# A change to a kernel

A Trainium2 kernel in raw Bass. Each change is traced through the code before it is run; then its result is given, and at the end why.

## The inputs

From the reference program:

~~~python
kernel_name = 'mk_xattn_ffn_d1_seqx_r4_0a30d2'
~~~

The reference program's inputs, by name, type and shape:

~~~text
x: float32 [128, 128, 256]
ctx_1024: float32 [128, 128, 256]
L0_xattn_wq: float32 [256, 256]
L0_xattn_wk: float32 [256, 256]
L0_xattn_wv: float32 [256, 256]
L0_xattn_wo: float32 [256, 256]
L0_ffn_W_in: float32 [256, 1024]
L0_ffn_b_in: float32 [1024]
L0_ffn_W_out: float32 [1024, 256]
L0_ffn_b_out: float32 [256]
~~~

## The kernel

This version passes the check below. Parts that the changes do not touch are left out, as marked.

~~~python
from contextlib import ExitStack
import concourse.bass as bass
from concourse import mybir
ALU = mybir.AluOpType
ACT = mybir.ActivationFunctionType
F32 = mybir.dt.float32
F16 = mybir.dt.float16
I16 = mybir.dt.int16
I32 = mybir.dt.int32
U32 = mybir.dt.uint32
AX_X = mybir.AxisListType.X
AX_XY = mybir.AxisListType.XY
RMAX = bass.bass_isa.ReduceOp.max
P = 128
HD = 16
NH = P // HD
NF = P // 2
KTOP = 4
UNROLL = 8
PEELED = 8
LAST = 5
INT16 = 32767.0
INT8 = 127.0
TINY = 1e-8
EPS = 1e-5
OUT_AFTER = (2, 4, 6, 7)
C_DFT = 0
C_INV = C_DFT + P
C_ID = C_INV
C_MASK = C_ID + P
C_IOTA = C_MASK + P
C_LOW = C_IOTA + HD
C_KEEP = C_LOW + 1
C_ALL = C_KEEP + 3
W_UP = 64.0
Q_DOWN = 2.0 ** -16
G_UP = P / 2.0
CORR_UP = W_UP * Q_DOWN * G_UP
# ... lines 39 to 67 left out
def xattn_ffn_kernel(nc, x, ctx_in, ctx_turned, wq, wk, wv, wo, w_in, b_in, w_out, b_out, table, inv_table, out, x1_dram):
    B, L, D = x.shape
    FF = w_in.shape[0]
    DC = D // P
    FC = FF // P
    PAIRS = B // 2
    QUADS = B // 4
# ... lines 75 to 80 left out
    with ExitStack() as ctx:
        def sb(name, shape, dt):
            return ctx.enter_context(nc.sbuf_tensor(name, shape, dt))
        def sem(name):
            return ctx.enter_context(nc.semaphore(name))
# ... lines 86 to 114 left out
        ARENA = 14700
        arena = sb("arena", [P, ARENA], F32)
        at = [0]
        def cut(n, words, shape):
            a = at[0]
            at[0] += n * words
            assert at[0] <= ARENA
            return [arena[:, a + k * words:a + (k + 1) * words].rearrange(shape[0], **shape[1]) for k in range(n)]
        PAIR = ("p (b d) -> p b d", dict(b=2))
        FOUR = ("p (c b l) -> p c b l", dict(c=2, b=2))
        xin = cut(UNROLL, 512, PAIR)
        cin = cut(2, 512, PAIR)
        cturn = cut(1, 512, ("p (c k) -> p c k", dict(c=2)))[0]
        xn = cut(1, 512, PAIR)[0]
        x1 = cut(1, 512, PAIR)[0]
        xn1 = cut(1, 512, PAIR)[0]
        FREQ = ("p (c r k) -> p c r k", dict(c=2, r=2))
        cf = cut(1, 512, FREQ)[0]
        HALVES = ("p (s k) -> p s k", dict(s=2))
        fx16 = cut(1, 512, HALVES)[0].bitcast(F16).rearrange("p s (c r k) -> p s c r k", c=2, r=2)
        qs = cut(1, 768, ("p (r e) -> p r e", dict(r=3)))[0]
        prod = cut(1, 1024, ("p (k r e) -> p k r e", dict(k=2, r=2)))[0]
        csum = prod[:, :, 0, :]
        cs16 = cut(1, 512, HALVES)[0].bitcast(F16).rearrange("p s (k e) -> p s k e", k=2)
        ct16 = cut(1, 512, HALVES)[0].bitcast(F16).rearrange("p s (c k) -> p s c k", c=2)
        vt = cut(2, 512, FOUR)
        mt = cut(1, 512, FOUR)[0]
        ot16 = cut(1, 512, HALVES)[0].bitcast(F16).rearrange("p s (c b l) -> p s c b l", c=2, b=2)
        SMALL = ("p (g k) -> p g k", dict(g=4))
        top = cut(2, 32, SMALL)
        lag = [v.bitcast(U32) for v in cut(2, 32, SMALL)]
        ex = cut(2, 16, SMALL)
        head_dim = cut(1, 16, SMALL)[0]
        head_dim_i = head_dim.bitcast(I32)
        shift = cut(1, 16, SMALL)[0]
        ssum = cut(1, 4, ("p (g k) -> p g k", dict(g=4)))[0]
        rsum = cut(1, 4, ("p (g k) -> p g k", dict(g=4)))[0]
        hot = cut(1, 256, ("p (g r k) -> p g r k", dict(g=4, r=HD)))[0]
        wsel = cut(1, 256, ("p (g r k) -> p g r k", dict(g=4, r=HD)))[0]
        wmix = cut(1, 64, ("p (g r) -> p g r", dict(g=4)))[0]
        wrep = cut(1, 512, ("p (g r h) -> p g r h", dict(g=4, r=HD)))[0]
        st1 = cut(1, 12, PAIR)[0]
        st2 = cut(1, 12, PAIR)[0]
        mv1 = cut(2, 4, PAIR)
        mv2 = cut(2, 4, PAIR)
        rs1 = cut(2, 2, ("p (b d) -> p b d", dict(b=2)))
        rs2 = cut(2, 2, ("p (b d) -> p b d", dict(b=2)))
        nm1 = cut(2, 2, ("p (b d) -> p b d", dict(b=2)))
        nm2 = cut(2, 2, ("p (b d) -> p b d", dict(b=2)))
        half = cut(1, 2, ("p (b d) -> p b d", dict(b=2)))[0]
        raw = xnt[:, :, :, :, :].rearrange("p n c b l -> p (n c b l)")[:, PAIRS * 512 - 9728:PAIRS * 512]
        w_in_raw = raw[:, 0:2048].rearrange("p (c d) -> p c d", c=FC)
# ... lines 167 to 175 left out
        gbuf = [v.bitcast(F16).rearrange("p (s f t) -> p s f t", s=2, f=FC)
                for v in cut(2, FC * 512, ("p (k) -> p k", {}))]
        yq = cut(1, 2048, ("p (m b d) -> p m b d", dict(m=2, b=4)))[0]
        bank = [ctx.enter_context(nc.psum_tensor(f"bank{n}", [P, 512], F32)) for n in range(8)]
        four = lambda n: bank[n][:, :].rearrange("p (c b l) -> p c b l", c=2, b=2)
        freq = lambda n: bank[n][:, :].rearrange("p (c r b f) -> p c r b f", c=2, r=2, b=2)
        pair = lambda n: bank[n][:, :].rearrange("p (b d) -> p b d", b=2)
        names = """const_in direct_in weights_in w_in_loaded ffn_in w_in_rounded w_in_back w_in_ready
# ... lines 184 to 190 left out
        S = {n: sem("s_" + n) for n in names}
# ... lines 192 to 197 left out
        def wait(eng, s, n):
            if isinstance(n, int) and n <= 0:
                return
            eng.wait_ge(s, n)
        def upto(n):
            return min(n, PAIRS) if isinstance(n, int) else n
        s_passed = sem("s_passed")
        def wait_apart(eng, s, n):
            eng.wait_ge(s, n)
            if not isinstance(n, int):
                eng.sem_inc(s_passed, 1)
        def steps(eng, step, last=LAST):
            for t in range(PEELED):
                step(t, t % UNROLL)
            with eng.Fori(PEELED // UNROLL, PAIRS // UNROLL) as j:
                for k in range(UNROLL):
                    step(j * UNROLL + k, k)
            for t in range(PAIRS, PAIRS + last):
                step(t, t % UNROLL)
        def active(t, lagged):
            if isinstance(t, int):
                return 0 <= t - lagged < PAIRS
            return True
        def landed(t, n):
            return 16 * (t // 2 + 1) if isinstance(t, int) else (t - n % 2) * 8 + 16
        block = ctx.enter_context(nc.Block())
        @block.sync
        def _(sp):
# ... lines 226 to 228 left out
            def rows(v, p):
                if isinstance(p, int):
                    return v[p]
                names = "abcde"[:len(v.shape) - 1]
                return v[(bass.ds(p, 1),) + (slice(None),) * (len(v.shape) - 1)].rearrange(
                    f"n {' '.join(names)} -> (n {names[0]}) {' '.join(names[1:])}")
            def load_x(t, n):
                wait(sp, S["x1_done"], t - (UNROLL - 1))
                sp.dma_start(xin[n], rows(x_v, t)).then_inc(s_x_in[n], 16)
            def load_context(t, n):
                wait(sp, S["front_cf"], t - 1)
                sp.dma_start(cin[n % 2], rows(c_v, t)).then_inc(s_c_in[n % 2], 16)
            def load_turned(p):
                wait(sp, S["ct_ready"], p)
                sp.dma_start(cturn, rows(ctx_turned, p)).then_inc(s_t_in, 16)
# ... lines 244 to 249 left out
            load_x(1, 1)
            load_context(1, 1)
            sp.dma_start(b_in_sb[:, :], b_in.rearrange("(c p) -> p c", p=P), allow_slow_non_contiguous=True).then_inc(S["ffn_in"], 16)
            sp.dma_start(b_out_sb[:, :], b_out.rearrange("(a n) -> a n", a=1).broadcast_to([P, D])).then_inc(S["ffn_in"], 16)
            def step(t, n):
                if active(t, 0) and not (isinstance(t, int) and t < 2):
                    load_x(t, n)
                if active(t, 1) and not (isinstance(t, int) and t < 3):
                    load_context(t - 1, n - 1)
                if active(t, 2):
                    load_turned(t - 2)
                if active(t, LAST + 1):
                    p = t - (LAST + 1)
                    wait(sp, S["x1_done"], p + 1)
                    sp.dma_start(rows(x1_v, p), x1).then_inc(s_x1_st, 16)
            steps(sp, step, LAST + 1)
            sp.wait_ge(s_x1_st, 16 * PAIRS)
            sp.wait_ge(S["rstd2"], PAIRS)
            sp.wait_ge(S["xnt_out"], PAIRS)
            def load_x1(q, m):
                wait(sp, s_out[m], 16 * ((q - m) // 2) if isinstance(q, int) else (q - m) * 8)
                sp.dma_start(yq[:, m, :, :], rows(x1_q, q)).then_inc(s_x1_ld[m], 16)
            def store(q, m):
                wait(sp, S["c_out"], q + 1)
                sp.dma_start(rows(out_q, q), yq[:, m, :, :]).then_inc(s_out[m], 16)
# ... lines 275 to 285 left out
        def _(pe):
            pe.wait_ge(S["const_in"], 16)
            pe.wait_ge(S["w_in_rounded"], 1)
            for f in range(FC):
                for c in range(DC):
                    last = nc.tensor.transpose(bank[f][:, c * P:(c + 1) * P], w_in_qt[:, f, c * P:(c + 1) * P], ident)
                last.then_inc(S["w_in_back"], 1)
            pe.wait_ge(S["direct_in"], 32)
            pe.wait_ge(S["w_split"], 1)
            pe.wait_ge(S["w_in_ready"], 2)
            PARTS = ((0, 0), (1, 0), (0, 1))
            def dft_context(p, n):
                m = n % 2
                wait(pe, s_c_in[m], landed(p, n))
                wait(pe, S["cf_out"], p)
                for c in range(DC):
                    for b in range(2):
                        last = nc.tensor.matmul(freq(1)[:, c, :, b, :], cin[m][:, b, c * P:(c + 1) * P], dft, start=True, stop=True)
                last.then_inc(S["front_cf"], 1)
            def dft_norm(p, n):
                m = n % 2
                wait(pe, S["ln1"], p + 1)
                wait(pe, S["fx_low"], p)
                for c in range(DC):
                    for b in range(2):
                        last = nc.tensor.matmul(freq(2)[:, c, :, b, :], xn[:, b, c * P:(c + 1) * P], dft, start=True, stop=True)
                last.then_inc(S["front_fx"], 1)
            def project_k(p):
                wait(pe, S["cf_out"], p + 1)
                wait(pe, S["terms_done"], p)
                for r in range(2):
                    for c in range(DC):
                        last = nc.tensor.matmul(bank[3][:, r * D:(r + 1) * D], cf[:, c, r, :], wk32[:, c, :],
                                                start=c == 0, stop=c == DC - 1)
                last.then_inc(S["k_done"], 1)
            def project_q(p):
                wait(pe, S["fx_low"], p + 1)
                wait(pe, S["q_patched"], p)
                for r in range(2):
                    for c in range(DC):
                        for n, (i, j) in enumerate(PARTS):
                            last = nc.tensor.matmul(bank[4][:, r * D:(r + 1) * D], fx16[:, i, c, r, :], w16[:, j, 0, c, :],
                                                    start=c == 0 and n == 0, stop=c == DC - 1 and n == 2)
                last.then_inc(S["q_done"], 1)
            def project_v(p, n):
                wait(pe, S["ct_ready"], p + 1)
                wait(pe, S["vt_out"], p)
                for e in range(DC):
                    for c in range(DC):
                        for k, (i, j) in enumerate(PARTS):
                            last = nc.tensor.matmul(bank[6][:, e * D:(e + 1) * D], w16[:, j, 1, c, e * P:(e + 1) * P],
                                                    ct16[:, i, c, :], start=c == 0 and k == 0, stop=c == DC - 1 and k == 2)
                last.then_inc(S["v_done"], 1)
            def mixing(p):
                wait(pe, S["wrep_done"], p + 1)
                wait(pe, S["x1_done"], p)
                for c in range(DC):
                    for b in range(2):
                        last = nc.tensor.transpose(four(0)[:, c, b, :], wrep[:, 2 * c + b, :, :].rearrange("p r h -> p (r h)"), ident)
                last.then_inc(S["mt_done"], 1)
            def turn_ln2(p, n):
                wait(pe, S["xn1_done"], p + 1)
                wait(pe, S["ot_low"], upto(p + 2))
                for c in range(DC):
                    for b in range(2):
                        last = nc.tensor.transpose(four(7)[:, c, b, :], xn1[:, b, c * P:(c + 1) * P], ident)
                last.then_inc(S["xnt_done"], 1)
            def attend(p, n):
                wait(pe, S["mt_out"], p + 1)
                wait(pe, S["vt_out"], p + 1)
                wait(pe, S["xnt_out"], p - 1)
                for c in range(DC):
                    for b in range(2):
                        last = nc.tensor.matmul(four(7)[:, c, b, :], vt[n % 2][:, c, b, :], mt[:, c, b, :], start=True, stop=True)
                last.then_inc(S["ot_done"], 1)
            def project_out(p):
                wait(pe, S["ot_low"], p + 1)
                wait(pe, S["mt_out"], p + 1)
                for b in range(2):
                    for c in range(DC):
                        for n, (i, j) in enumerate(PARTS):
                            last = nc.tensor.matmul(pair(0)[:, b, :], ot16[:, i, c, b, :], w16[:, j, 2, c, :],
                                                    start=c == 0 and n == 0, stop=c == DC - 1 and n == 2)
                last.then_inc(S["y_done"], 1)
            def inverse(p):
                wait(pe, S["cs_ready"], p + 1)
                wait(pe, S["top_done"], p)
                for e in range(DC):
                    for k in range(2):
                        for n, (i, j) in enumerate(PARTS):
                            last = nc.tensor.matmul(bank[5][:, e * D:(e + 1) * D], cs16[:, i, k, e * P:(e + 1) * P],
                                                    inv16[:, j, k, :], start=k == 0 and n == 0, stop=k == 1 and n == 2)
                last.then_inc(S["inv_done"], 1)
            def step(t, n):
                if active(t, 1):
                    dft_context(t - 1, n - 1)
                    dft_norm(t - 1, n - 1)
                if active(t, 4):
                    mixing(t - 4)
                if active(t, 3):
                    project_v(t - 3, n - 3)
                if active(t, 1):
                    project_q(t - 1)
                if active(t, 4):
                    attend(t - 4, n - 4)
                if active(t, 2):
                    inverse(t - 2)
                if active(t, 1):
                    project_k(t - 1)
                if active(t, 4):
                    project_out(t - 4)
                if active(t, 5):
                    turn_ln2(t - 5, n - 5)
            steps(pe, step)
            pe.wait_ge(S["top_done"], PAIRS)
            pe.wait_ge(S["x1_done"], PAIRS)
            pe.wait_ge(S["xnt_out"], PAIRS)
            def hidden(q, f, b):
                for s in range(2):
                    for c in range(DC):
                        rhs = xq[:, bass.ds(q, 1), s, c, :].rearrange("p q t -> p (q t)")
                        last = nc.tensor.matmul(bank[b][:, :], win16[:, c, f * P:(f + 1) * P], rhs,
                                                start=s == 0 and c == 0, stop=s == 1 and c == DC - 1)
                return last
# ... lines 410 to 415 left out
            def output(q, m, tchunk):
                wait(pe, S["c_out"], q)
                for f in range(FC):
                    wait(pe, S["c_lo"], q * FC + (f + 1))
                    for s in range(2):
                        last = nc.tensor.matmul(bank[4 + tchunk][:, 0:D], gbuf[m][:, s, f, tchunk * P:(tchunk + 1) * P],
                                                wout16[:, f, :], start=f == 0 and s == 0, stop=f == FC - 1 and s == 1)
                last.then_inc(S["c_y"], 1)
            def quad(q, m, has_hidden, has_output):
                for f in range(FC):
                    if has_hidden:
                        wait(pe, S["c_gelu"], q * FC + (f - 3))
                        hidden(q, f, f % 4).then_inc(S["c_mm"], 1)
                    if has_output and f in OUT_AFTER:
                        output(q - 1, 1 - m, OUT_AFTER.index(f))
# ... lines 431 to 437 left out
        def _(act):
            def copy(dst, src, done):
                nc.scalar.activation(dst, src, ACT.Copy).then_inc(S[done], 1)
            act.wait_ge(S["weights_in"], 48)
            nc.scalar.activation(w16[:, 0], w_attn_raw, ACT.Copy, scale=W_UP).then_inc(S["w_high"], 1)
            for f in range(FC // 2):
                act.wait_ge(S["w_in_back"], f + 1)
# ... lines 445 to 447 left out
            def normalize(dst, src, rs, nm, done):
                for b in range(2):
                    last = nc.scalar.activation(dst[:, b, :], src[:, b, :], ACT.Identity, bias=nm[:, b, :], scale=rs[:, b, :])
                last.then_inc(S[done], 1)
            def step(t, n):
                if active(t, 3):
                    p, m = t - 3, (n - 3) % 2
                    act.wait_ge(S["shift_done"], p + 1)
                    wait(act, S["w16_done"], p - 1)
                    nc.scalar.activation(ex[m], shift, ACT.Exp, scale=1.0 / CORR_UP).then_inc(S["exp_done"], 1)
                if active(t, 1):
                    p = t - 1
                    act.wait_ge(S["front_cf"], p + 1)
                    wait(act, S["k_done"], p)
                    copy(cf.rearrange("p c r k -> p (c r k)"), bank[1][:, :], "cf_out")
                    act.wait_ge(S["front_fx"], p + 1)
                    wait(act, S["q_done"], p)
                    copy(fx16[:, 0].rearrange("p c r k -> p (c r k)"), bank[2][:, :], "fx_out")
                if active(t, 2):
                    p = t - 2
                    act.wait_ge(S["sums_done"], p + 1)
                    wait(act, S["inv_done"], p)
                    copy(cs16[:, 0], csum, "sum_high")
                if active(t, 3):
                    p, m = t - 3, (n - 3) % 2
                    act.wait_ge(S["v_done"], p + 1)
                    wait(act, S["ot_done"], p - 1)
                    nc.scalar.activation(vt[m].rearrange("p c b l -> p (c b l)"), bank[6][:, :], ACT.Copy, scale=1.0 / W_UP).then_inc(S["vt_out"], 1)
                if active(t, 1):
                    p = t - 1
                    act.wait_ge(S["q_done"], p + 1)
                    wait(act, S["terms_done"], p)
                    nc.scalar.activation(qs[:, 0, :], bank[4][:, 0:D], ACT.Copy, scale=Q_DOWN)
                    nc.scalar.activation(qs[:, 1, :], bank[4][:, D:2 * D], ACT.Copy, scale=keep)
                    nc.scalar.activation(qs[:, 2, :], bank[4][:, 0:D], ACT.Copy, scale=minus_keep).then_inc(S["q_out"], 1)
                if active(t, 4):
                    p = t - 4
                    act.wait_ge(S["ot_done"], p + 1)
                    wait(act, S["y_done"], p)
                    copy(ot16[:, 0].rearrange("p c b l -> p (c b l)"), bank[7][:, :], "ot_out")
                if active(t, 2):
                    p, m = t - 2, n % 2
                    wait(act, s_t_in, p * 16 + 16)
                    wait(act, S["v_done"], p)
                    copy(ct16[:, 0], cturn, "ct_high")
                if active(t, 5):
                    p, m = t - 5, (n - 5) % 2
                    act.wait_ge(S["rstd2"], p + 1)
                    wait(act, S["xmax_part"], p)
                    wait(act, S["xnt_done"], p)
                    normalize(xn1, x1, rs2[m], nm2[m], "xn1_done")
                if active(t, 3):
                    p = t - 3
                    act.wait_ge(S["w16_done"], p + 1)
                    wait(act, S["mt_done"], p)
                    copy(wrep, wmix.unsqueeze(3).broadcast_to([P, 4, HD, NH]), "wrep_done")
                if active(t, 0):
                    act.wait_ge(S["rstd1"], t + 1)
                    wait(act, S["front_fx"], t)
                    normalize(xn, xin[n], rs1[n % 2], nm1[n % 2], "ln1")
                if active(t, 5):
                    p = t - 5
                    act.wait_ge(S["xnt_done"], p + 1)
                    dst = xnt[:, p, :, :, :] if isinstance(p, int) else xnt[:, bass.ds(p, 1), :, :, :].rearrange("p n c b l -> p (n c) b l")
                    copy(dst, four(7), "xnt_out")
            steps(act, step)
            act.wait_ge(S["x_scale"], 1)
            def gelu(dst, b, f, done):
                nc.scalar.activation(dst, bank[b][:, :], ACT.Gelu, bias=b_in_sb[:, f:f + 1],
                                     scale=z_scale[:, f:f + 1]).then_inc(S[done], 1)
            act.nop().then_inc(S["b_gelu"], FC)
            def first(q):
                for f in range(FC):
                    act.wait_ge(S["b_mm"], q * FC + (f + 1))
                    act.wait_ge(S["b_max"], q * FC + (f + 1))
                    gelu(hid[f % 4], f, f, "b_gelu")
# ... lines 524 to 527 left out
            def quad(q):
                for f in range(FC):
                    act.wait_ge(S["c_mm"], q * FC + (f + 1))
                    wait(act, S["c_hq"], q * FC + (f - 3))
                    gelu(hid[f % 4], f % 4, f, "c_gelu")
# ... lines 533 to 536 left out
        def _(pool):
            pool.wait_ge(S["wo_chain"], 1)
            nc.gpsimd.partition_all_reduce(wo_top, wo_part, P, RMAX).then_inc(S["wtop_all"], 1)
            pool.wait_ge(S["w_in_ready"], 2)
            nc.gpsimd.memset(half, -0.5).then_inc(S["half_ready"], 1)
            pool.wait_ge(S["half_ready"], 1)
            def rstd(p, m, mv, rs, nm, stats, chain, taken, done):
                pool.wait_ge(S[stats], p + 1)
                wait_apart(pool, S[stats], p + 1)
                if not isinstance(p, int) or p > 1:
                    wait_apart(pool, S[taken], p - 1)
                nc.gpsimd.tensor_scalar(nm[m], mv[m][:, :, 0:1], -1.0, None, ALU.mult)
                nc.gpsimd.tensor_scalar(rs[m], mv[m][:, :, 1:2], EPS, None, ALU.add).then_inc(S[chain], 1)
                pool.wait_ge(S[chain], p * 2 + 1)
                nc.gpsimd.tensor_tensor(rs[m], rs[m], half, ALU.pow).then_inc(S[chain], 1)
                pool.wait_ge(S[chain], p * 2 + 2)
                nc.gpsimd.tensor_tensor(nm[m], nm[m], rs[m], ALU.mult).then_inc(S[done], 1)
            def step(t, n):
                if active(t, 5):
                    rstd(t - 5, (n - 5) % 2, mv2, rs2, nm2, "ln2_stats", "p2", "xn1_done", "rstd2")
                if active(t, 2):
                    p = t - 2
                    pool.wait_ge(S["sum_high"], p + 1)
                    nc.gpsimd.tensor_tensor(cs16[:, 1], csum, cs16[:, 0], ALU.subtract).then_inc(S["cs_ready"], 1)
                if active(t, 0):
                    rstd(t, n % 2, mv1, rs1, nm1, "ln1_stats", "p1", "ln1", "rstd1")
                if active(t, 2):
                    p, m = t - 2, n % 2
                    pool.wait_ge(S["ct_high"], p + 1)
                    nc.gpsimd.tensor_tensor(ct16[:, 1], cturn, ct16[:, 0], ALU.subtract).then_inc(S["ct_ready"], 1)
                if active(t, 1):
                    p = t - 1
                    pool.wait_ge(S["terms_done"], p + 1)
                    wait(pool, S["cs_ready"], p)
                    nc.gpsimd.tensor_tensor(csum, prod[:, :, 0, :], prod[:, :, 1, :], ALU.add).then_inc(S["sums_done"], 1)
            steps(pool, step)
            pool.wait_ge(S["sc_chain"], 1)
            nc.gpsimd.partition_all_reduce(x_amax, xm_part, P, RMAX).then_inc(S["xmax_all"], 1)
            pool.wait_ge(S["hmax_part"], 1)
            nc.gpsimd.partition_all_reduce(h_amax, hm_part, P, RMAX).then_inc(S["hmax_all"], 1)
            def bias(q, m):
                wait(pool, s_x1_ld[m], 16 * ((q - m) // 2 + 1) if isinstance(q, int) else (q - m) * 8 + 16)
                nc.gpsimd.tensor_tensor(yq[:, m, :, :], yq[:, m, :, :], b_out_sb[:, :].unsqueeze(1).broadcast_to([P, 4, D]),
                                        ALU.add).then_inc(S["c_x1b"], 1)
            with pool.Fori(0, QUADS // 2) as i:
                bias(i * 2, 0)
                bias(i * 2 + 1, 1)
        @block.vector
        def _(dve):
            V = nc.vector
            chain = [0]
            def link(ins):
                chain[0] += 1
                ins.then_inc(S["w_chain"], 1)
                dve.wait_ge(S["w_chain"], chain[0])
            def round_rows(raw, top_, up, ints):
                link(V.tensor_reduce(top_[:, :], raw, AX_X, ALU.max, apply_absolute_value=True))
                link(V.tensor_scalar(top_[:, :], top_[:, :], TINY, None, ALU.max))
                link(V.reciprocal(up[:, :], top_[:, :]))
                link(V.tensor_scalar(up[:, :], up[:, :], INT8, None, ALU.mult))
                link(V.tensor_tensor(ints, raw, up[:, :].unsqueeze(2).broadcast_to([P, FC, D]), ALU.mult))
            dve.wait_ge(S["w_in_loaded"], 16)
            round_rows(w_in_raw, win_max, win_up, w_in_i)
            V.tensor_copy(w_in_qt, w_in_i).then_inc(S["w_in_rounded"], 1)
            dve.wait_ge(S["w_high"], 1)
            flat = lambda v: v.rearrange("p w c n -> p (w c n)")
            V.scalar_tensor_tensor(flat(w16[:, 1]), flat(w_attn_raw), W_UP, flat(w16[:, 0]), ALU.mult, ALU.subtract).then_inc(S["w_split"], 1)
            dve.wait_ge(S["ffn_in"], 48)
            round_rows(w_out_raw, wout_max, wout_up, w_out_i)
            V.tensor_copy(wout16[:, :, :], w_out_i)
            V.tensor_reduce(wo_part, wout_max[:, :], AX_X, ALU.max).then_inc(S["wo_chain"], 1)
            for f in range(FC // 2, FC):
                dve.wait_ge(S["w_in_back"], f + 1)
                last = V.tensor_copy(win16[:, :, f * P:(f + 1) * P], bank[f][:, 0:D].rearrange("p (c e) -> p c e", c=DC))
            last.then_inc(S["w_in_ready"], 1)
            dve.wait_ge(S["wtop_all"], 1)
            link(V.reciprocal(wo_topr, wo_top))
            link(V.tensor_scalar(wout_rel[:, :], wout_max[:, :], wo_topr, None, ALU.mult))
            dve.wait_ge(S["w_in_ready"], 2)
            def norm1(t, n):
                m = n % 2
                wait(dve, s_x_in[n], 16 * (t // UNROLL + 1) if isinstance(t, int) else (t - n) * (16 // UNROLL) + 16)
                wait(dve, S["ln1_stats"], t)
                for b in range(2):
                    last = V.bn_stats(st1[:, b, :], xin[n][:, b, :])
                last.then_inc(S["ln_chain"], 1)
                wait_apart(dve, S["ln_chain"], t + 1)
                if not isinstance(t, int) or t > 1:
                    wait_apart(dve, S["rstd1"], t - 1)
                for b in range(2):
                    last = V.bn_aggr(mv1[m][:, b, :], st1[:, b, :])
                last.then_inc(S["ln1_stats"], 1)
            def select(p, n):
                m = n % 2
                dve.wait_ge(S["hd_done"], p + 1)
                V.tensor_tensor(hot, cst[:, C_IOTA:C_IOTA + HD].unsqueeze(1).unsqueeze(3).broadcast_to([P, 4, HD, KTOP]),
                                head_dim_i.unsqueeze(2).broadcast_to([P, 4, HD, KTOP]), ALU.is_equal).then_inc(S["w_chain"], 1)
                dve.wait_ge(S["exp_done"], p + 1)
                V.tensor_reduce(ssum[:, :, 0:1], ex[m], AX_X, ALU.add).then_inc(S["w_chain"], 1)
                dve.wait_ge(S["w_chain"], p * 5 + (base + 1))
                V.tensor_tensor(wsel, hot, ex[m].unsqueeze(2).broadcast_to([P, 4, HD, KTOP]), ALU.mult).then_inc(S["w_chain"], 1)
                dve.wait_ge(S["w_chain"], p * 5 + (base + 2))
                V.reciprocal(rsum[:, :, 0:1], ssum[:, :, 0:1]).then_inc(S["w_chain"], 1)
                dve.wait_ge(S["w_chain"], p * 5 + (base + 3))
                wait(dve, S["wrep_done"], p)
                V.tensor_reduce(wmix, wsel, AX_X, ALU.add).then_inc(S["w_chain"], 1)
                dve.wait_ge(S["w_chain"], p * 5 + (base + 5))
                V.tensor_tensor(wmix, wmix, rsum[:, :, 0:1].broadcast_to([P, 4, HD]), ALU.mult).then_inc(S["w16_done"], 1)
            def mix_out(p):
                dve.wait_ge(S["mt_done"], p + 1)
                wait(dve, S["ot_done"], p)
                V.tensor_tensor(mt.rearrange("p c b l -> p (c b) l"), four(0).rearrange("p c b l -> p (c b) l"),
                                mask.unsqueeze(1).broadcast_to([P, 4, P]), ALU.mult).then_inc(S["mt_out"], 1)
            def take_low(dst, src, high, ready, done, p):
                dve.wait_ge(S[ready], p + 1)
                V.tensor_tensor(dst, src, high, ALU.subtract).then_inc(S[done], 1)
            def products(p):
                dve.wait_ge(S["q_out"], p + 1)
                V.scalar_tensor_tensor(qs[:, 2, :], bank[4][:, D:2 * D], drop, qs[:, 2, :], ALU.mult, ALU.add).then_inc(S["q_patched"], 1)
                dve.wait_ge(S["k_done"], p + 1)
                wait(dve, S["cs_ready"], p)
                ps = bank[3][:, :].rearrange("p (r e) -> p r e", r=2)
                V.tensor_tensor(prod[:, 0, :, :], qs[:, 0:2, :], ps, ALU.mult)
                dve.wait_ge(S["q_patched"], p + 1)
                V.tensor_tensor(prod[:, 1, :, :], qs[:, 1:3, :], ps, ALU.mult).then_inc(S["terms_done"], 1)
            def residual(p, n):
                m = n % 2
                dve.wait_ge(S["y_done"], p + 1)
                wait(dve, s_x1_st, p * 16)
                wait(dve, S["xn1_done"], p)
                V.scalar_tensor_tensor(x1, pair(0), 1.0 / W_UP, xin[n], ALU.mult, ALU.add).then_inc(S["x1_done"], 1)
                dve.wait_ge(S["x1_done"], p + 1)
                wait(dve, S["ln2_stats"], p)
                for b in range(2):
                    last = V.bn_stats(st2[:, b, :], x1[:, b, :])
                last.then_inc(S["x_chain"], 1)
                wait_apart(dve, S["x_chain"], p + 1)
                if not isinstance(p, int) or p > 1:
                    wait_apart(dve, S["rstd2"], p - 1)
                for b in range(2):
                    last = V.bn_aggr(mv2[m][:, b, :], st2[:, b, :])
                last.then_inc(S["ln2_stats"], 1)
            def magnitude(p, n):
                wait_apart(dve, S["xn1_done"], p + 1)
                V.tensor_reduce(xmax[:, bass.ds(p, 1)], xn1, AX_XY, ALU.max, apply_absolute_value=True).then_inc(S["xmax_part"], 1)
            def top_lags(p, n):
                m = n % 2
                wait_apart(dve, S["inv_done"], p + 1)
                for g in range(4):
                    last = V.max(top[m][:, g, :], four(5)[:, g // 2, g % 2, :])
                last.then_inc(S["sc_top"], 1)
                dve.wait_ge(S["sc_top"], p * 2 + 1)
                wait(dve, S["exp_done"], p)
                V.tensor_tensor(shift, top[m][:, :, 0:KTOP], top[m][:, :, 0:1].broadcast_to([P, 4, KTOP]), ALU.subtract).then_inc(S["shift_done"], 1)
                for g in range(4):
                    last = V.max_index(lag[m][:, g, :], top[m][:, g, :], four(5)[:, g // 2, g % 2, :])
                last.then_inc(S["top_done"], 1)
                dve.wait_ge(S["top_done"], p + 1)
                V.scalar_tensor_tensor(head_dim_i, lag[m][:, :, 0:KTOP], -1.0, low.unsqueeze(1).broadcast_to([P, 4, KTOP]),
                                       ALU.mult, ALU.add).then_inc(S["sc_top"], 1)
                dve.wait_ge(S["sc_top"], p * 2 + 2)
                V.tensor_scalar(head_dim_i, head_dim_i, HD - 1, None, ALU.bitwise_and).then_inc(S["hd_done"], 1)
            base = chain[0]
            def step(t, n):
                if active(t, 5):
                    residual(t - 5, (n - 5) % UNROLL)
                if active(t, 1):
                    take_low(fx16[:, 1].rearrange("p c r k -> p (c r k)"), bank[2][:, :],
                        fx16[:, 0].rearrange("p c r k -> p (c r k)"), "fx_out", "fx_low", t - 1)
                if active(t, 4):
                    mix_out(t - 4)
                if active(t, 3):
                    select(t - 3, n - 3)
                if active(t, 0):
                    norm1(t, n)
                if active(t, 4):
                    take_low(ot16[:, 1].rearrange("p c b l -> p (c b l)"), bank[7][:, :],
                        ot16[:, 0].rearrange("p c b l -> p (c b l)"), "ot_out", "ot_low", t - 4)
                if active(t, 2):
                    top_lags(t - 2, n - 2)
                if active(t, 1):
                    products(t - 1)
                if active(t, 5):
                    magnitude(t - 5, n - 5)
            steps(dve, step)
            sc = [0]
            def then(ins):
                sc[0] += 1
                ins.then_inc(S["sc_chain"], 1)
                dve.wait_ge(S["sc_chain"], sc[0])
            dve.wait_ge(S["xmax_part"], PAIRS)
            then(V.tensor_reduce(xm_part, xmax[:, :], AX_X, ALU.max))
            dve.wait_ge(S["xmax_all"], 1)
            then(V.tensor_scalar(x_amax, x_amax, TINY, None, ALU.max))
            then(V.reciprocal(x_up, x_amax))
            then(V.tensor_scalar(x_up, x_up, INT16, None, ALU.mult))
            then(V.tensor_scalar(z_scale[:, :], win_max[:, :], x_amax, 1.0 / INT8, ALU.mult, ALU.mult))
            V.tensor_scalar(z_scale[:, :], z_scale[:, :], 1.0 / INT16, None, ALU.mult).then_inc(S["x_scale"], 1)
            def round_x(q):
                src = xnt[:, bass.ds(q * 2, 2), :, :, :].rearrange("p n c b l -> p c n (b l)")
                wait(dve, S["xlo_done"], q)
                V.tensor_scalar(xi, src, x_up, None, ALU.mult).then_inc(S["xi_done"], 1)
                dve.wait_ge(S["xi_done"], q + 1)
                V.tensor_copy(xq[:, bass.ds(q, 1), 0, :, :].rearrange("p q c t -> p (q c t)"),
                              xi.rearrange("p c n t -> p (c n t)")).then_inc(S["xhi_done"], 1)
                dve.wait_ge(S["xhi_done"], q + 1)
                V.tensor_tensor(xq[:, bass.ds(q, 1), 1, :, :].rearrange("p q c t -> p (q c t)"),
                                xi.rearrange("p c n t -> p (c n t)"),
                                xq[:, bass.ds(q, 1), 0, :, :].rearrange("p q c t -> p (q c t)"),
                                ALU.subtract).then_inc(S["xlo_done"], 1)
            dve.wait_ge(S["xnt_out"], PAIRS)
            round_x(0)
            V.engine_nop().then_inc(S["b_max"], 4)
            def largest(q):
                for f in range(FC):
                    dve.wait_ge(S["b_gelu"], q * FC + (f + 1 + FC))
                    V.tensor_reduce(hmax[:, bass.ds(q, 1), f], hid[f % 4], AX_X, ALU.max, apply_absolute_value=True).then_inc(S["b_max"], 1)
            with dve.Fori(0, QUADS - 1) as q:
                round_x(q + 1)
# ... lines 756 to 763 left out
            then(V.tensor_scalar(y_scale, y_scale, 1.0 / INT16, None, ALU.mult))
            V.tensor_scalar(h_up, h_up, INT16, None, ALU.mult).then_inc(S["h_scale"], 1)
            dve.wait_ge(S["h_scale"], 1)
            def round_h(q, m):
                for f in range(FC):
                    dve.wait_ge(S["c_gelu"], q * FC + (f + 1))
                    V.tensor_scalar(hq[f % 2], hid[f % 4], h_up, None, ALU.mult).then_inc(S["c_hq"], 1)
                    if f == 0:
                        wait(dve, S["c_y"], (q - 1) * 4)
                    dve.wait_ge(S["c_hq"], q * FC + (f + 1))
                    V.tensor_scalar(gbuf[m][:, 0, f, :], hq[f % 2], wout_rel[:, f:f + 1], None, ALU.mult).then_inc(S["c_hi"], 1)
                    dve.wait_ge(S["c_hi"], q * FC + (f + 1))
                    V.scalar_tensor_tensor(gbuf[m][:, 1, f, :], hq[f % 2], wout_rel[:, f:f + 1], gbuf[m][:, 0, f, :],
                                           ALU.mult, ALU.subtract).then_inc(S["c_lo"], 1)
            def finish(q, m):
                dve.wait_ge(S["c_x1b"], q + 1)
                for k in range(4):
                    dve.wait_ge(S["c_y"], q * 4 + (k + 1))
                    last = V.scalar_tensor_tensor(yq[:, m, k, :], bank[4 + k][:, 0:D], y_scale, yq[:, m, k, :], ALU.mult, ALU.add)
                last.then_inc(S["c_out"], 1)
# ... lines 784 to 793 left out
_INS = ["x", "ctx_1024", "ctx_turned", "L0_xattn_wq", "L0_xattn_wk", "L0_xattn_wv", "L0_xattn_wo",
        "L0_ffn_W_in", "L0_ffn_b_in", "L0_ffn_W_out", "L0_ffn_b_out"]
def kernel(**inputs):
# ... lines 797 to 805 left out
    for name in _INS:
# ... lines 807 to 813 left out
        args.append(nc.dram_tensor(f"in_{name}", a.shape, _mybir.dt.from_np(a.dtype), kind="ExternalInput").ap())
    for name, table in zip(("table", "inverse_table"), constants()):
        arrays[name] = table
        args.append(nc.dram_tensor(name, table.shape, _mybir.dt.from_np(table.dtype), kind="ExternalInput").ap())
    shape = inputs["x"].shape
    args.append(nc.dram_tensor("out_0", shape, _mybir.dt.float32, kind="ExternalOutput").ap())
    args.append(nc.dram_tensor("x1_scratch", shape, _mybir.dt.float32, kind="Internal").ap())
# ... lines 821 to 823 left out
~~~

## The check

Each version is built for the chip and then run in the instruction-level simulator with its race detector on. The run must end, and the outputs must be finite and agree with the reference within bounds. A version can fail by a data race, a semaphore race, a deadlock, NaN or inf, wrong values, a read of memory that it has not written, or a refusal by the build. The simulator fills memory that was never written with NaN and refuses most reads of bytes that still belong to an earlier tile. The race detector takes semaphore waits and drains, with what follows from them, as order. Queue order serves between TensorE's matmuls and transposes, except in the row-tile case below; on another engine it does not order a compute instruction's write after an earlier compute instruction's read, whatever the distance. It also counts as data races, when nothing orders them, two engines on one PSUM bank and 32-partition quadrant, reads included; two matmuls from different row tiles of one tiling mode into one bank and quadrant; and two Pool instructions in which different Q7 cores both read or both write the same 16 partitions, the cores being counted from each operand's start partition. A wait on an engine's compute instruction covers its earlier compute instructions. Most reads of SBUF or PSUM bytes last written under another tensor's name are refused, padding included.

## Change 1, to the kernel above

~~~diff
--- before.py
+++ after.py
@@ -150,7 +150,7 @@
         ssum = cut(1, 4, ("p (g k) -> p g k", dict(g=4)))[0]
         rsum = cut(1, 4, ("p (g k) -> p g k", dict(g=4)))[0]
         hot = cut(1, 256, ("p (g r k) -> p g r k", dict(g=4, r=HD)))[0]
-        wsel = cut(1, 256, ("p (g r k) -> p g r k", dict(g=4, r=HD)))[0]
+        ot32 = cut(1, 512, FOUR)[0]
         wmix = cut(1, 64, ("p (g r) -> p g r", dict(g=4)))[0]
         wrep = cut(1, 512, ("p (g r h) -> p g r h", dict(g=4, r=HD)))[0]
         st1 = cut(1, 12, PAIR)[0]
@@ -256,12 +256,12 @@
                     load_x(t, n)
                 if active(t, 1) and not (isinstance(t, int) and t < 3):
                     load_context(t - 1, n - 1)
-                if active(t, 2):
-                    load_turned(t - 2)
                 if active(t, LAST + 1):
                     p = t - (LAST + 1)
                     wait(sp, S["x1_done"], p + 1)
                     sp.dma_start(rows(x1_v, p), x1).then_inc(s_x1_st, 16)
+                if active(t, 2):
+                    load_turned(t - 2)
             steps(sp, step, LAST + 1)
             sp.wait_ge(s_x1_st, 16 * PAIRS)
             sp.wait_ge(S["rstd2"], PAIRS)
@@ -345,7 +345,7 @@
                 last.then_inc(S["mt_done"], 1)
             def turn_ln2(p, n):
                 wait(pe, S["xn1_done"], p + 1)
-                wait(pe, S["ot_low"], upto(p + 2))
+                wait(pe, S["ot_out"], upto(p + 2))
                 for c in range(DC):
                     for b in range(2):
                         last = nc.tensor.transpose(four(7)[:, c, b, :], xn1[:, b, c * P:(c + 1) * P], ident)
@@ -377,13 +377,15 @@
                                                     inv16[:, j, k, :], start=k == 0 and n == 0, stop=k == 1 and n == 2)
                 last.then_inc(S["inv_done"], 1)
             def step(t, n):
+                if active(t, 5):
+                    project_out(t - 5)
                 if active(t, 1):
                     dft_context(t - 1, n - 1)
                     dft_norm(t - 1, n - 1)
+                if active(t, 3):
+                    project_v(t - 3, n - 3)
                 if active(t, 4):
                     mixing(t - 4)
-                if active(t, 3):
-                    project_v(t - 3, n - 3)
                 if active(t, 1):
                     project_q(t - 1)
                 if active(t, 4):
@@ -392,8 +394,6 @@
                     inverse(t - 2)
                 if active(t, 1):
                     project_k(t - 1)
-                if active(t, 4):
-                    project_out(t - 4)
                 if active(t, 5):
                     turn_ln2(t - 5, n - 5)
             steps(pe, step)
@@ -484,7 +484,9 @@
                     p = t - 4
                     act.wait_ge(S["ot_done"], p + 1)
                     wait(act, S["y_done"], p)
-                    copy(ot16[:, 0].rearrange("p c b l -> p (c b l)"), bank[7][:, :], "ot_out")
+                    nc.scalar.activation(ot16[:, 0].rearrange("p c b l -> p (c b l)"), bank[7][:, :], ACT.Copy)
+                    wait(act, S["ot_low"], p)
+                    copy(ot32.rearrange("p c b l -> p (c b l)"), bank[7][:, :], "ot_out")
                 if active(t, 2):
                     p, m = t - 2, n % 2
                     wait(act, s_t_in, p * 16 + 16)
@@ -564,6 +566,9 @@
                     p, m = t - 2, n % 2
                     pool.wait_ge(S["ct_high"], p + 1)
                     nc.gpsimd.tensor_tensor(ct16[:, 1], cturn, ct16[:, 0], ALU.subtract).then_inc(S["ct_ready"], 1)
+                if active(t, 4):
+                    pool.wait_ge(S["ot_out"], t - 4 + 1)
+                    nc.gpsimd.tensor_tensor(ot16[:, 1], ot32, ot16[:, 0], ALU.subtract).then_inc(S["ot_low"], 1)
                 if active(t, 1):
                     p = t - 1
                     pool.wait_ge(S["terms_done"], p + 1)
@@ -613,33 +618,37 @@
             link(V.reciprocal(wo_topr, wo_top))
             link(V.tensor_scalar(wout_rel[:, :], wout_max[:, :], wo_topr, None, ALU.mult))
             dve.wait_ge(S["w_in_ready"], 2)
-            def norm1(t, n):
-                m = n % 2
+            def statistics1(t, n):
                 wait(dve, s_x_in[n], 16 * (t // UNROLL + 1) if isinstance(t, int) else (t - n) * (16 // UNROLL) + 16)
                 wait(dve, S["ln1_stats"], t)
                 for b in range(2):
                     last = V.bn_stats(st1[:, b, :], xin[n][:, b, :])
                 last.then_inc(S["ln_chain"], 1)
+            def moments1(t, n):
+                m = n % 2
                 wait_apart(dve, S["ln_chain"], t + 1)
                 if not isinstance(t, int) or t > 1:
                     wait_apart(dve, S["rstd1"], t - 1)
                 for b in range(2):
                     last = V.bn_aggr(mv1[m][:, b, :], st1[:, b, :])
                 last.then_inc(S["ln1_stats"], 1)
-            def select(p, n):
+            def spread(p, n):
                 m = n % 2
                 dve.wait_ge(S["hd_done"], p + 1)
                 V.tensor_tensor(hot, cst[:, C_IOTA:C_IOTA + HD].unsqueeze(1).unsqueeze(3).broadcast_to([P, 4, HD, KTOP]),
                                 head_dim_i.unsqueeze(2).broadcast_to([P, 4, HD, KTOP]), ALU.is_equal).then_inc(S["w_chain"], 1)
                 dve.wait_ge(S["exp_done"], p + 1)
                 V.tensor_reduce(ssum[:, :, 0:1], ex[m], AX_X, ALU.add).then_inc(S["w_chain"], 1)
+            def select(p, n):
+                m = n % 2
                 dve.wait_ge(S["w_chain"], p * 5 + (base + 1))
-                V.tensor_tensor(wsel, hot, ex[m].unsqueeze(2).broadcast_to([P, 4, HD, KTOP]), ALU.mult).then_inc(S["w_chain"], 1)
+                V.tensor_tensor(hot, hot, ex[m].unsqueeze(2).broadcast_to([P, 4, HD, KTOP]), ALU.mult).then_inc(S["w_chain"], 1)
                 dve.wait_ge(S["w_chain"], p * 5 + (base + 2))
                 V.reciprocal(rsum[:, :, 0:1], ssum[:, :, 0:1]).then_inc(S["w_chain"], 1)
                 dve.wait_ge(S["w_chain"], p * 5 + (base + 3))
                 wait(dve, S["wrep_done"], p)
-                V.tensor_reduce(wmix, wsel, AX_X, ALU.add).then_inc(S["w_chain"], 1)
+                V.tensor_reduce(wmix, hot, AX_X, ALU.add).then_inc(S["w_chain"], 1)
+            def weigh(p):
                 dve.wait_ge(S["w_chain"], p * 5 + (base + 5))
                 V.tensor_tensor(wmix, wmix, rsum[:, :, 0:1].broadcast_to([P, 4, HD]), ALU.mult).then_inc(S["w16_done"], 1)
             def mix_out(p):
@@ -650,9 +659,10 @@
             def take_low(dst, src, high, ready, done, p):
                 dve.wait_ge(S[ready], p + 1)
                 V.tensor_tensor(dst, src, high, ALU.subtract).then_inc(S[done], 1)
-            def products(p):
+            def patch_q(p):
                 dve.wait_ge(S["q_out"], p + 1)
                 V.scalar_tensor_tensor(qs[:, 2, :], bank[4][:, D:2 * D], drop, qs[:, 2, :], ALU.mult, ALU.add).then_inc(S["q_patched"], 1)
+            def products(p):
                 dve.wait_ge(S["k_done"], p + 1)
                 wait(dve, S["cs_ready"], p)
                 ps = bank[3][:, :].rearrange("p (r e) -> p r e", r=2)
@@ -660,7 +670,6 @@
                 dve.wait_ge(S["q_patched"], p + 1)
                 V.tensor_tensor(prod[:, 1, :, :], qs[:, 1:3, :], ps, ALU.mult).then_inc(S["terms_done"], 1)
             def residual(p, n):
-                m = n % 2
                 dve.wait_ge(S["y_done"], p + 1)
                 wait(dve, s_x1_st, p * 16)
                 wait(dve, S["xn1_done"], p)
@@ -670,6 +679,8 @@
                 for b in range(2):
                     last = V.bn_stats(st2[:, b, :], x1[:, b, :])
                 last.then_inc(S["x_chain"], 1)
+            def moments2(p, n):
+                m = n % 2
                 wait_apart(dve, S["x_chain"], p + 1)
                 if not isinstance(p, int) or p > 1:
                     wait_apart(dve, S["rstd2"], p - 1)
@@ -679,12 +690,14 @@
             def magnitude(p, n):
                 wait_apart(dve, S["xn1_done"], p + 1)
                 V.tensor_reduce(xmax[:, bass.ds(p, 1)], xn1, AX_XY, ALU.max, apply_absolute_value=True).then_inc(S["xmax_part"], 1)
-            def top_lags(p, n):
+            def top_values(p, n):
                 m = n % 2
                 wait_apart(dve, S["inv_done"], p + 1)
                 for g in range(4):
                     last = V.max(top[m][:, g, :], four(5)[:, g // 2, g % 2, :])
                 last.then_inc(S["sc_top"], 1)
+            def top_places(p, n):
+                m = n % 2
                 dve.wait_ge(S["sc_top"], p * 2 + 1)
                 wait(dve, S["exp_done"], p)
                 V.tensor_tensor(shift, top[m][:, :, 0:KTOP], top[m][:, :, 0:1].broadcast_to([P, 4, KTOP]), ALU.subtract).then_inc(S["shift_done"], 1)
@@ -694,6 +707,7 @@
                 dve.wait_ge(S["top_done"], p + 1)
                 V.scalar_tensor_tensor(head_dim_i, lag[m][:, :, 0:KTOP], -1.0, low.unsqueeze(1).broadcast_to([P, 4, KTOP]),
                                        ALU.mult, ALU.add).then_inc(S["sc_top"], 1)
+            def head_lags(p):
                 dve.wait_ge(S["sc_top"], p * 2 + 2)
                 V.tensor_scalar(head_dim_i, head_dim_i, HD - 1, None, ALU.bitwise_and).then_inc(S["hd_done"], 1)
             base = chain[0]
@@ -703,19 +717,30 @@
                 if active(t, 1):
                     take_low(fx16[:, 1].rearrange("p c r k -> p (c r k)"), bank[2][:, :],
                         fx16[:, 0].rearrange("p c r k -> p (c r k)"), "fx_out", "fx_low", t - 1)
+                if active(t, 5):
+                    moments2(t - 5, n - 5)
+                if active(t, 3):
+                    spread(t - 3, n - 3)
                 if active(t, 4):
                     mix_out(t - 4)
                 if active(t, 3):
                     select(t - 3, n - 3)
                 if active(t, 0):
-                    norm1(t, n)
-                if active(t, 4):
-                    take_low(ot16[:, 1].rearrange("p c b l -> p (c b l)"), bank[7][:, :],
-                        ot16[:, 0].rearrange("p c b l -> p (c b l)"), "ot_out", "ot_low", t - 4)
+                    statistics1(t, n)
+                if active(t, 3):
+                    weigh(t - 3)
+                if active(t, 0):
+                    moments1(t, n)
                 if active(t, 2):
-                    top_lags(t - 2, n - 2)
+                    top_values(t - 2, n - 2)
+                if active(t, 1):
+                    patch_q(t - 1)
+                if active(t, 2):
+                    top_places(t - 2, n - 2)
                 if active(t, 1):
                     products(t - 1)
+                if active(t, 2):
+                    head_lags(t - 2)
                 if active(t, 5):
                     magnitude(t - 5, n - 5)
             steps(dve, step)
~~~

### Trace

1. The hunks, in order.
 - Arena: `wsel` (256 words) goes, `ot32 = cut(1, 512, FOUR)` comes; later cuts move up 256 words.
 - SP: `load_turned(t - 2)` moves behind the x1 store.
 - PE `turn_ln2`: its `ot_low` wait becomes `ot_out` (bank 7).
 - PE step: `project_out` goes from the end of a step, index t-4, to the start of the next, index t-5; `project_v` goes before `mixing` (banks 0, 6).
 - ACT: the ot copy becomes two activations from bank 7, into `ot16[:, 0]` and `ot32`, with a wait on `ot_low`.
 - Pool: new subtract into `ot16[:, 1]`, increments `ot_low`.
 - DVE: `norm1`, `select`, `products`, `residual`, `top_lags` are split; `hot` is multiplied in place; the ot `take_low` call goes; the step is reordered.

2. Does the arena still fit? Words: xin 4096, cin 1024, cturn through cf 5×512 → 7680; fx16 8192; qs 8960; prod 9984; cs16, ct16 11008; vt 12032; mt, ot16 13056; top and lag 13184; ex 13216; head_dim, shift 13248; ssum, rsum 13256; hot 13512; ot32 14024; wmix 14088; wrep 14600; st1, st2 14624; mv 14640; rs and nm 14656; half 14658. That is 14658 of 14700, 168 bytes to spare. The later `gbuf` cut alone exceeds what remains, so the counter must be reset in the omitted lines. Buffers alias within one tensor name, `arena`.

3. SP order. At step t the store of t-6 needs `x1_done` ≥ t-5, given by DVE step t-1. Then `load_turned(t-2)` needs `ct_ready` ≥ t-2, from Pool step t-1. ACT uses that load at its own step t. Could DVE step t-1 need something behind it? Its residual (t-6) needs store t-7, issued at SP step t-1 before that step's `load_turned`. No cycle runs through here.

4. Bank 7. In step t PE attends index t-4 into bank 7, ACT reads it twice, and `turn_ln2(t-5)` then overwrites it. `wait(pe, S["ot_out"], upto(p + 2))` is t-3, met by the second activation of index t-4, which covers the first. With p = PAIRS-1 the bound caps at PAIRS. No DVE or Pool read of bank 7 remains. The next attend waits `xnt_out` ≥ p-1, so ACT's transpose read is over.

5. Bank 0. PE step t: `project_out(t-5)` waits `mt_out` ≥ t-4, so DVE has read the mixing result of t-5. Then `mixing(t-4)` waits `x1_done` ≥ t-4, the residual of t-5. That residual is first in DVE step t and needs `y_done` ≥ t-4, given by the project_out at the head of this PE step. It matters that project_out precedes mixing; it does. First trip t=5: project_out(0), residual(0), mixing(1) after `x1_done` ≥ 1. At t=4, mixing(0) skips its zero wait. Last trip t = PAIRS+4: project_out(PAIRS-1), still within `LAST` = 5.

6. ot16 and ot32, index p.
 - ACT waits `ot_done` ≥ p+1 and `y_done` ≥ p before writing `ot16[:, 0]`. `y_done` p means PE finished with index p-1, and PE had waited `ot_low` ≥ p, so Pool's read of the old high half is also over.
 - ACT waits `ot_low` ≥ p before writing `ot32`: Pool's read of p-1 is over.
 - Pool waits `ot_out` ≥ p+1, covering both activations, so `ot32` is written before its first read.
 - Does Pool's write of `ot16[:, 1]` race PE's read of p-1? ACT passed `y_done` ≥ p before `ot_out` rose, so the order carries over.
 - PE's project_out waits `ot_low` ≥ p+1, which now comes from Pool alone, and ACT's high half is behind it.

7. Operand legality. The Pool subtract takes `ot32` fp32 and `ot16[:, 0]` fp16, both SBUF, [128, 2, 2, 128], output fp16 SBUF. The Trainium skill's PSUM page says GpSimd cannot touch PSUM; staging through `ot32` respects that. All operands start at partition 0, so each Q7 core keeps its own 16 partitions. The value is the fp32 of bank 7 less its fp16 rounding, as the DVE subtract computed.

8. Weight chain. Per index: hot is 1, ssum 2, product 3, reciprocal 4, reduce 5; five increments, still `p * 5`. The in-place product waits for 1 and uses the same pattern for input and output. The reduce waits for 3, hence reads the product. The next `spread` overwrites `hot`: the reduce was number 5, awaited in `weigh`. `ssum` is likewise safe, reciprocal being number 4.

9. `rsum` is less direct: reciprocal of t-3 overwrites what `weigh(t-4)` read. Does a wait stand between? In step t `mix_out(t-4)` waits `mt_done` ≥ t-3, which follows `wrep_done` and `w16_done` of t-4. It precedes `select(t-3)`. The reciprocal sits in `select`, so it is ordered. `wmix` is guarded by `wrep_done` ≥ p.

10. Other splits. `moments1` waits `ln_chain` ≥ t+1; `statistics1` waits `ln1_stats` ≥ t before refilling `st1`. `moments2` waits `x_chain` ≥ p+1; its m is (n-5)%2, the same parity as ((n-5)%8)%2. `residual` no longer uses m. `top_values` gives `sc_top` 2p+1, `top_places` 2p+2, and `head_lags` waits 2p+2. `top_places` rewrites `head_dim` of t-2 after `spread(t-3)` read it, which the `w_chain` base+1 wait in `select` closes. `patch_q` passes `q_out` before `products` reads qs, and the `q_patched` wait stays before the second product.

11. A middle step for cycles, step t. PE: project_out (earlier `ot_low`), dft, project_v (`ct_ready` from step t-1), mixing (DVE residual), project_q (DVE `fx_low`), attend (DVE mix_out), inverse (`cs_ready` of t-2), project_k, turn_ln2. DVE up to mix_out needs only residual, `fx_out`, `rstd2` of an older index, `hd_done` of step t-1, and `exp_done`, which is ACT's first item. ACT reaches `vt` after `sums_done` from Pool step t-1, then `qs`, then ot after attend. Pool: rstd2 needs moments2, now early in DVE's step; cs; rstd1 needs moments1, behind weigh; ct; ot; sums. The new Pool wait before sums needs ACT's ot, which needs attend, and attend needs nothing from sums of t-1. `ct_high` comes after ot on ACT and needs SP only. DVE top_values needs inverse, which needs Pool's cs, placed before rstd1. Each edge points backward or to an earlier item in another queue.

12. End of phase. The SP gate to `yq` has `rstd2`, `xnt_out` and stores complete. Pool's last ot read precedes `y_done`, `x1_done` and therefore `xnt_out`, so reuse of arena bytes by the second phase comes after `ot32`. The exact second-phase layout is left out.

13. Weighing. No race, cycle, unwritten read or value change was found. The riskiest new access is Pool's write of `ot16[:, 1]` against PE's read of the previous index; ACT's `wait(act, S["y_done"], p)` ahead of `ot_out` closes it. What remains is the omitted code and the narrow 42-word margin. The forecast is a pass.

Verdict before the run: it passes the check (chance of passing: 88 in 100).

### Result

The version passed the check.

## Why change 1 passed

A near version deadlocked:

~~~text
DeadlockException: Deadlock detected!
simulate(): machine quiescent with 37 timeline(s) still parked — deadlock:
  core 0 I-2755: parked on SemWait { wait: SyncWait { sync_type: semaphore, id: 116, ant_name: Some("s_front_cf"), wait_mode: sem_ge_imm, wait_value: Some(5), wait_reg: None }, receive_overhead_ns: 4 }
  core 0 I-3658: parked on SemWait { wait: SyncWait { sync_type: semaphore, id: 115, ant_name: Some("s_ln2_stats"), wait_mode: sem_ge_imm, wait_value: Some(1), wait_reg: None }, receive_overhead_ns: 8 }
[cut]
~~~

From that version to this one:

~~~diff
--- before.py
+++ after.py
@@ -361,5 +361,5 @@
             def project_out(p):
                 wait(pe, S["ot_low"], p + 1)
-                wait(pe, S["mt_out"], upto(p + 2))
+                wait(pe, S["mt_out"], p + 1)
                 for b in range(2):
                     for c in range(DC):
@@ -700,9 +700,9 @@
                 m = n % 2
                 dve.wait_ge(S["sc_top"], p * 2 + 1)
+                wait(dve, S["exp_done"], p)
+                V.tensor_tensor(shift, top[m][:, :, 0:KTOP], top[m][:, :, 0:1].broadcast_to([P, 4, KTOP]), ALU.subtract).then_inc(S["shift_done"], 1)
                 for g in range(4):
                     last = V.max_index(lag[m][:, g, :], top[m][:, g, :], four(5)[:, g // 2, g % 2, :])
                 last.then_inc(S["top_done"], 1)
-                wait(dve, S["exp_done"], p)
-                V.tensor_tensor(shift, top[m][:, :, 0:KTOP], top[m][:, :, 0:1].broadcast_to([P, 4, KTOP]), ALU.subtract).then_inc(S["shift_done"], 1)
                 dve.wait_ge(S["top_done"], p + 1)
                 V.scalar_tensor_tensor(head_dim_i, lag[m][:, :, 0:KTOP], -1.0, low.unsqueeze(1).broadcast_to([P, 4, KTOP]),
~~~

The version holds because everything `project_out` waits for comes from an earlier PE step. It now opens step t with index t-5, ahead of `dft_context` and `mixing(t - 4)`. Its line `wait(pe, S["mt_out"], p + 1)` asks for t-4, which `mix_out(t-5)` gave after the previous step's mixing. That count also suffices for safety: DVE has read the mixing result of t-5 before PE overwrites bank 0.

The near version asked for `upto(p + 2)`. At t=5, `project_out(0)` then needs `mt_out` ≥ 2. That is `mix_out(1)`, which waits for `mt_done` ≥ 2 from `mixing(1)`, queued behind `project_out(0)` on PE. PE thus waits on its own later work.

The message fits. The wait on `s_front_cf` for 5 matches ACT at t=5 (p=4), because `dft_context(4)` sits behind the stuck call. The wait on `s_ln2_stats` for 1 matches Pool's `rstd(0)`: `residual(0)` needs `y_done`, which never rises. The printed part does not show PE's own wait, so that link comes from the code. The rule, also from the code, is that a wait at the head of an in-order queue cannot need an increment that depends on a later item there. The reordered `shift` closes no cycle by the printed lines; it was not run alone.

On a chip. No chip run of this version is shown, and a pass in the simulator leaves that open.

The trace in hindsight. Steps 5 and 11 decided it: step 5 put `project_out(t-5)` before `mixing(t-4)` with `mt_out` at t-4, and step 11 found every edge pointing to earlier work. Step 11 says that `ct_high` needs SP only, while ACT's copy also has `wait(act, S["v_done"], p)` on PE; ACT has already met that count at its `vt` item, so the conclusion stands. Recounted: the arena ends at word 14658 of 14700, 42 words or 168 bytes spare; `w_chain` takes five increments per index. Step 2's reset of the cut counter and step 12's second-phase layout rest on left-out lines; the pass settles both for this simulator run. Step 13 named the `ot16[:, 1]` write as riskiest, whereas the near run broke at the `mt_out` count that step 5 had checked.

To carry over. When a pipelined call moves to the head of an engine's step with its index shifted, recompute each awaited count at the first active trip and check that no producer depends on an instruction now queued behind it on that engine.
